# A change to a kernel

A Trainium2 kernel in Tile. Each change is traced through the code before it is run; then its result is given, and at the end why.

## The inputs

From the reference program:

~~~python
kernel_name = 'mk_sandwich_d2_jaxref_r4_1eff1b'
~~~

The reference program's inputs, by name, type and shape:

~~~text
L0_attn_x: float32 [8, 1024, 256]
L0_attn_Wq1: float32 [256, 256]
L0_attn_Wq2: float32 [256, 256]
L0_attn_Wk1: float32 [256, 256]
L0_attn_Wk2: float32 [256, 256]
L0_attn_Wv: float32 [256, 512]
L0_attn_Wo: float32 [512, 256]
L0_attn_lq1: float32 [16, 16]
L0_attn_lk1: float32 [16, 16]
L0_attn_lq2: float32 [16, 16]
L0_attn_lk2: float32 [16, 16]
L0_ffn_W1: float32 [1024, 256]
L0_ffn_b1: float32 [1024]
L0_ffn_W2: float32 [256, 1024]
L0_ffn_b2: float32 [256]
L1_attn_W1: float32 [256, 512]
L1_attn_b1: float32 [512]
L1_attn_W2: float32 [256, 256]
L1_attn_b2: float32 [256]
L1_attn_conv_shared_weight: float32 [16, 15]
L1_ffn_gate_w: float32 [16, 256]
L1_ffn_gate_b: float32 [16]
L1_ffn_We1: float32 [16, 256, 128]
L1_ffn_be1: float32 [16, 128]
L1_ffn_We2: float32 [16, 128, 256]
L1_ffn_be2: float32 [16, 256]
L1_ffn_We3: float32 [16, 256, 128]
L1_ffn_be3: float32 [16, 128]
L1_ffn_ws1: float32 [256, 256]
L1_ffn_bs1: float32 [256]
L1_ffn_ws2: float32 [256, 256]
L1_ffn_bs2: float32 [256]
L1_ffn_ws3: float32 [256, 256]
L1_ffn_bs3: float32 [256]
~~~

## The kernel

This version passes the check below. Parts that the changes do not touch are left out, as marked.

~~~python
import math
from contextlib import ExitStack
import concourse.bass as bass
import concourse.tile as tile
from concourse import mybir
from concourse.bass import ds
from concourse.masks import make_causal_mask, make_identity
from concourse._compat import with_exitstack
F32 = mybir.dt.float32
BF16 = mybir.dt.bfloat16
F32R = mybir.dt.float32r
I32 = mybir.dt.int32
U32 = mybir.dt.uint32
AF = mybir.ActivationFunctionType
ALU = mybir.AluOpType
AX = mybir.AxisListType
PSUM = bass.MemoryType.PSUM
P = 128
EPS = 1e-5
LAM_INIT = 0.8 - 0.6 * math.exp(-0.3 * 11)
NEG = -1e30
@with_exitstack
# ... lines 23 to 31 left out
):
    nc = tc.nc
    B, T, D = x.shape
    NB = T // P
    ND = D // P
    H, HD = lq1.shape
    VD = 2 * HD
    HC = P // VD
    NHC = H // HC
    FF = F1.shape[0]
    NF = FF // P
    TAPS = cw.shape[1]
    PAD = TAPS // 2
    E = gate_w.shape[0]
    NG = 4
    TG = 512
    GB = TG // P
    NGRP = T // TG
    const = ctx.enter_context(tc.tile_pool(name="const", bufs=1))
    small = ctx.enter_context(tc.tile_pool(name="small", bufs=3))
    dram = ctx.enter_context(tc.tile_pool(name="dram", bufs=1, space=bass.MemoryType.DRAM))
    x1 = dram.tile([B, T, D], F32, name="x1")
    f1d = dram.tile([P, ND, FF], F32, name="f1d")
    f2d = dram.tile([P, NF, D], F32, name="f2d")
    wall = dram.tile([E, P, 3 * D + 2], F32, name="wall")
    zd = dram.tile([B * T, D], F32, name="zd")
    xnd = [dram.tile([n * T, D], F32, name=f"xnd{k}") for k, n in enumerate((2, 2, 2, 1, 1))]
    yd = [
        dram.tile([(2 * n * NB + E - 1) * P, D], F32, name=f"yd{k}") for k, n in enumerate((2, 2, 2, 1, 1))
    ]
    ident = const.tile([P, P], F32, name="ident")
    make_identity(nc, ident)
    ident16 = const.tile([P, P], BF16, name="ident16")
    nc.vector.tensor_copy(ident16, ident)
    causal = const.tile([P, P], F32, name="causal")
    make_causal_mask(nc, causal, mask_val=NEG)
    ones = const.tile([P, P], F32, name="ones")
    nc.vector.memset(ones, 1.0)
    nhalf = const.tile([P, H], F32, name="nhalf")
    nc.vector.memset(nhalf, -0.5)
    NH = cw.shape[0]
    WB = 2 * P
    skew_rows = dram.tile([NH, P * WB], F32, name="skew")
# ... lines 75 to 78 left out
    def inv_std(var, n, tag):
        ve = small.tile([P, n], F32, tag=f"ve{tag}", name="ve")
        nc.gpsimd.tensor_scalar(ve, var, EPS, 1.0, ALU.add, ALU.mult)
        rstd = small.tile([P, n], F32, tag=f"rstd{tag}", name="rstd")
        nc.gpsimd.tensor_tensor(rstd, ve, nhalf[:, :n], ALU.pow)
        return rstd
    def ln_transposed(xb, n0, dst, c0, work, psum, xn_tag="xn", psum_tag="pt", xn_bufs=None):
        st = small.tile([P, GB, 6], F32, tag="lnst", name="lnst")
        mv = small.tile([P, GB, 2], F32, tag="lnmv", name="lnmv")
# ... lines 88 to 92 left out
        xn = work.tile([P, GB, D], F32, tag=xn_tag, name="xn", bufs=xn_bufs)
        for n in range(GB):
            nc.vector.tensor_scalar(
                xn[:, n, :], xb[:, n0 + n, :], mv[:, n, 0:1], rstd[:, n : n + 1],
                ALU.subtract, ALU.mult,
            )
        for dc in range(ND):
            pt = psum.tile([P, TG], F32, tag=psum_tag, name="pt")
# ... lines 101 to 108 left out
    def ln_halves(xb, n0, hi, lo, work, psum):
        st = small.tile([P, GB, 6], F32, tag="lnst", name="lnst")
        mv = small.tile([P, GB, 2], F32, tag="lnmv", name="lnmv")
# ... lines 112 to 116 left out
        xn = work.tile([P, GB, D], F32, tag="xn", name="xn")
# ... lines 118 to 122 left out
        for dc in range(ND):
            pt = psum.tile([P, TG], F32, tag="pt", name="pt")
            for n in range(GB):
                nc.tensor.transpose(
                    pt[:, n * P : (n + 1) * P], xn[:, n, dc * P : (dc + 1) * P], ident
                )
            nc.scalar.copy(hi[:, dc, :], pt)
            nc.vector.tensor_tensor(lo[:, dc, :], pt, hi[:, dc, :].bitcast(F32), ALU.subtract)
    def add_normed(y, xs, work, store=None):
        st = small.tile([P, 6], F32, tag="arst", name="arst")
        nc.vector.bn_stats(st, y)
        mv = small.tile([P, 2], F32, tag="armv", name="armv")
        nc.vector.bn_aggr(mv, st)
        rstd = inv_std(mv[:, 1:2], 1, "ar")
        yn = work.tile([P, D], F32, tag="yn", name="yn")
        nc.vector.tensor_scalar(yn, y, mv[:, 0:1], rstd, ALU.subtract, ALU.mult)
        nc.gpsimd.tensor_tensor(xs, xs, yn, ALU.add)
        if store is not None:
            nc.sync.dma_start(store, xs)
    nrow = NF + C1.shape[1] // P + 2 * E + 2 * (ws1.shape[1] // P)
    biasT = const.tile([P, nrow], F32, name="biasT")
    col = {}
    right = [ExitStack() for _ in range(3)]
    def on_right(k, name, bufs, **kw):
        return right[k].enter_context(tc.tile_pool(name=name, bufs=bufs, side="right", **kw))
# ... lines 148 to 153 left out
    with ExitStack() as L:
        wp = L.enter_context(tc.tile_pool(name="attn_w", bufs=1))
        p1 = L.enter_context(tc.tile_pool(name="attn_1", bufs=1))
        p2 = L.enter_context(tc.tile_pool(name="attn_2", bufs=2))
        p3 = L.enter_context(tc.tile_pool(name="attn_3", bufs=3))
        ps_s = L.enter_context(tc.tile_pool(name="ps_s", bufs=3, space=PSUM))
        ps_v = L.enter_context(tc.tile_pool(name="ps_v", bufs=1, space=PSUM))
        causal16 = wp.tile([P, GB, P], BF16, name="causal16")
        for n in range(GB):
            nc.vector.tensor_copy(causal16[:, n, :], causal)
        NQ = H // 2
        VC = VD - 1
        def pm_tile(name):
            return ps_m.tile([P, 512], F32, tag="pm", name=name)
        WQ = r1.tile([P, ND, NQ // 2, 2, 4, HD], F32, name="WQ")
        WK = r1.tile([P, ND, NQ // 2, 2, 4, HD], F32, name="WK")
        scale = 1.0 / math.sqrt(HD)
        for m, (wq, wk) in enumerate(((Wq1, Wk1), (Wq2, Wk2))):
            for w, dst, s in ((wq, WQ, scale), (wk, WK, 1.0)):
                stage = p2.tile([P, ND, D], F32, tag="e", bufs=4, name="stage")
# ... lines 174 to 183 left out
        WV = r1.tile([P, ND, H, VD], F32, name="WV")
        nc.scalar.dma_start(WV.rearrange("p c h v -> p c (h v)"), Wv.rearrange("(c p) e -> p c e", p=P))
        for dc in range(ND):
            vm = small.tile([P, H], F32, tag="hmu", name="vm")
            nc.vector.tensor_reduce(vm, WV[:, dc, :, :], AX.X, ALU.add)
            nc.vector.tensor_scalar_mul(vm, vm, 1.0 / VD)
            nc.vector.tensor_tensor(
                WV[:, dc, :, :], WV[:, dc, :, :],
                vm.unsqueeze(2).to_broadcast([P, H, VD]), ALU.subtract,
            )
        WO = q1.tile([P, NHC, D], F32, name="WO")
        nc.scalar.dma_start(WO, Wo.rearrange("(c p) e -> p c e", p=P))
        ones_r = const.tile([P, P], F32R, name="ones_r")
        nc.vector.tensor_copy(ones_r, ones)
        lam_e = []
        for n, (lq, lk) in enumerate(((lq1, lk1), (lq2, lk2))):
            a = q2.tile([P, H, HD], F32, tag="w2", name="lama")
            c = q2.tile([P, H, HD], F32, tag="w2", name="lamb")
            for t, src in ((a, lq), (c, lk)):
                nc.sync.dma_start(
                    t.rearrange("p h d -> p (h d)"),
                    src.rearrange("h d -> (h d)").partition_broadcast(P),
                )
            nc.vector.tensor_mul(a, a, c)
            s = p1.tile([P, H], F32, tag="lams", name="lams")
            nc.vector.tensor_reduce(s, a, AX.X, ALU.add)
            e = p1.tile([P, H], F32, tag=f"lame{n}", name="lame")
            nc.scalar.activation(e, s, AF.Exp)
            lam_e.append(e)
        nlam = const.tile([P, H], F32, name="nlam")
        nc.vector.tensor_sub(nlam, lam_e[1], lam_e[0])
        nc.vector.tensor_scalar_add(nlam, nlam, -LAM_INIT)
        def bias_columns():
            rows = q2.tile([nrow, P], F32, tag="w2", name="brows")
# ... lines 218 to 224 left out
            ):
                n = ap.shape[0]
                nc.sync.dma_start(rows[at : at + n, :], ap)
                col[name] = at
                at += n
            pt = pm_tile("pt")
            nc.tensor.transpose(pt[:, :nrow], rows, ident[:nrow, :nrow])
            nc.vector.tensor_copy(biasT, pt[:, :nrow])
        now, waiting, count = [0], [], [0]
        def lazily(fn, columns, first, due):
            count[0] += 1
            waiting.append((now[0] + due, count[0], now[0] + first, columns, fn))
        def catch_up(room):
            for item in sorted(waiting):
                due, _, first, columns, fn = item
                if first <= now[0] and (due <= now[0] or columns <= room):
                    waiting.remove(item)
                    room -= columns
                    fn()
        xnTs, Vs, Os, quads, maxima = {}, {}, {}, {}, {}
        def ln_group(b, g):
            xa = r2.tile([P, GB, D], F32, tag="xa", name="xa")
# ... lines 247 to 249 left out
            st = small.tile([P, GB, 6], F32, tag="lnst", name="lnst")
            mv = small.tile([P, GB, 2], F32, tag="lnmv", name="lnmv")
            rstd = []
            def stats(n):
                nc.vector.bn_stats(st[:, n, :], xa[:, n, :])
            def power():
                for n in range(GB):
                    nc.vector.bn_aggr(mv[:, n, :], st[:, n, :])
                rstd.append(inv_std(mv[:, :, 1], GB, "ln"))
            def normalize(n):
                nc.vector.tensor_scalar(
                    xa[:, n, :], xa[:, n, :], mv[:, n, 0:1], rstd[0][:, n : n + 1],
                    ALU.subtract, ALU.mult,
                )
# ... lines 264 to 269 left out
            xnT = r2.tile([P, ND, TG], F32, tag=f"xnT{g}", bufs=1, name="xnT")
# ... lines 271 to 279 left out
        def values(b, n):
            V = p2.tile([P, H, VD], F32, tag="V", bufs=15, name="V")
# ... lines 282 to 293 left out
        def queries_keys(b, a):
            for W, k, g in ((WK, "K", 0), (WQ, "Q", 0), (WQ, "Q", 1), (WK, "K", 1)):
                C = r1.tile([P, 2, TG], F32R, tag=f"{k}C{g}", name=f"{k}C")
                compact[b, a, k, g] = C
                w = TG // 2 if g == 0 and W is WQ else TG
                raw = r1.tile([P, TG], F32, tag="raw", name="raw")
                for t0 in range(0, TG, w):
                    tok = slice(t0, t0 + w)
                    pq = pm_tile("pq")
                    for dc in range(ND):
# ... lines 304 to 317 left out
        def spread_rows(b, c, k, g):
            src = compact[b, c // 2, k, g]
            dst = p3.tile([P, 2, TG], F32R, tag=f"{k}{g}", bufs=2 + (k == "QK"[1 - g]), name=k)
            quads.setdefault((b, c), {})[k, g] = dst
            for p in range(2):
                rows = slice(64 * (c % 2) + 32 * p, 64 * (c % 2) + 32 * p + 32)
                d = dst[:, p, :].bitcast(F32).rearrange("(r s) t -> r s t", s=4)
                for s in range(4):
                    half = s % 2 if k == "Q" else s // 2
                    nc.sync.dma_start(d[:, s, :], src[rows, half, :].bitcast(F32))
            yield
        def max_rows(b, c):
            nmx, low, high = maxima.pop((b, c))
            hl = p2.tile([P, 4, 2, NB], F32R, tag="hl", name="hl")
            nc.vector.tensor_tensor(nmx[:, :, 1:], nmx[:, :, 1:], low[:, :, 1:], ALU.min)
            nc.vector.tensor_tensor(
                nmx[:, :, GB + 1 :], nmx[:, :, GB + 1 :], high[:, :, 1:], ALU.min
            )
            nc.vector.tensor_copy(hl[:, :, 0, :], nmx)
            nc.vector.tensor_tensor(hl[:, :, 1, :], nmx, hl[:, :, 0, :].bitcast(F32), ALU.subtract)
            yield
            pt = pm_tile("pt")
            nc.tensor.transpose(
                pt[: 8 * NB, :P], hl.bitcast(F32).rearrange("p m s i -> p (m s i)"), ident
            )
            mt = p2.tile([8 * NB, P], F32, tag="mt", name="mt")
            nc.scalar.copy(mt, pt[: 8 * NB, :P])
            M = p2.tile([P, T], F32R, tag="M", name="M")
            for m in range(4):
                for s in range(2):
                    r0 = (2 * m + s) * NB
                    nc.sync.dma_start(
                        M[32 * m + s : 32 * m + s + 1, :].bitcast(F32), mt[r0 : r0 + NB, :]
                    )
            quads[b, c]["M"] = M
            yield
        def attn_out(b, g):
            O, done = Os.pop((b, g)), []
            def head_norm(n):
                o = O[:, n, :, :]
                sq = q2.tile([P, H, VD], F32, tag="w2", name="hsq")
                var = small.tile([P, H], F32, tag="hvar", name="hvar")
                rstd = []
                def squares():
                    nc.vector.tensor_reduce(o[:, :, VC], o[:, :, :VC], AX.X, ALU.add, negate=True)
                    lazily(lambda: nc.scalar.activation(sq, o, AF.Square), 0, 1, 1)
                    lazily(variance, 700, 2, 3)
                def variance():
                    nc.vector.tensor_reduce(var, sq, AX.X, ALU.add)
                    nc.vector.tensor_scalar_mul(var, var, 1.0 / VD)
                    rstd.append(inv_std(var, H, "h"))
                    lazily(scale, 700, 2, 2)
                def scale():
                    nc.vector.tensor_scalar_mul(rstd[0], rstd[0], 1.0 - LAM_INIT)
                    nc.vector.tensor_tensor(
                        o, o, rstd[0].unsqueeze(2).to_broadcast([P, H, VD]), ALU.mult
                    )
                    done.append(n)
                lazily(squares, 600, (0, 1, 3, 6)[n], (0, 3, 5, 10)[n])
            for n in range(GB):
                head_norm(n)
            yield
            for n in range(GB):
                pt = pm_tile("pt")
                assert n in done
                of = O[:, n, :, :].rearrange("p h v -> p (h v)")
                for c in range(NHC):
                    nc.tensor.transpose(
                        pt[:, c * P : (c + 1) * P], of[:, c * P : (c + 1) * P], ident
                    )
                mT = q3.tile([P, NHC, P], F32, tag="mT", name="mT")
                nc.scalar.copy(mT.rearrange("p c q -> p (c q)"), pt)
                merged[b, g * GB + n] = mT
                yield
        merged = {}
        def project(b, i):
            xr = q2.tile([P, D], F32, tag="xr", name="xr")
# ... lines 395 to 401 left out
            y = q2.tile([P, D], F32, tag="y", name="y")
            nc.scalar.copy(y, py[:, :D])
            mv = small.tile([P, 2], F32, tag="armv", name="armv")
            rstd = []
            def stats():
                st = small.tile([P, 6], F32, tag="arst", name="arst")
                nc.vector.bn_stats(st, y)
                nc.vector.bn_aggr(mv, st)
                rstd.append(inv_std(mv[:, 1:2], 1, "ar"))
                lazily(add, 400, 1, 3)
            def add():
                nc.vector.tensor_scalar(y, y, mv[:, 0:1], rstd[0], ALU.subtract, ALU.mult)
                nc.gpsimd.tensor_tensor(xr, xr, y, ALU.add)
                nc.sync.dma_start(x1[b, i * P : (i + 1) * P, :], xr)
            lazily(stats, 600, 1, 3)
            yield
        def ternary(W, dst, tag):
            rows, cols = W.shape[0] // P, W.shape[1] // P
            src = [(r, c) for r in range(rows) for c in range(0, cols, 2)]
            ab = small.tile([P, len(src)], F32, tag=f"tab{tag}", bufs=1, name="tern_ab")
            hs = small.tile([P, 1], F32, tag=f"ths{tag}", bufs=1, name="tern_hs")
            nhs = small.tile([P, 1], F32, tag=f"tnhs{tag}", bufs=1, name="tern_nhs")
            def load(n):
                r, c = src[n]
                w = r1.tile([P, 2 * P], F32, tag="tw", name="tern_w")
                nc.sync.dma_start(w, W[r * P : (r + 1) * P, c * P : (c + 2) * P])
                return w
# ... lines 429 to 437 left out
            s1 = small.tile([P, 1], F32, tag="tern_s", bufs=1, name="tern_s")
# ... lines 439 to 441 left out
            sc = small.tile([P, 1], F32, tag=f"tsc{tag}", bufs=1, name="tern_sc")
# ... lines 443 to 448 left out
            def signs(n):
                w = load(n)
                lo = r1.tile([P, 2 * P], F32, tag="tlo", name="tern_lo")
                wt = r1.tile([P, 2 * P], F32, tag="tt", name="tern_t")
                def compare():
                    nc.vector.tensor_scalar(lo, w, nhs, None, ALU.is_lt)
                    nc.vector.scalar_tensor_tensor(wt, w, hs, lo, ALU.is_gt, ALU.subtract)
                lazily(compare, 800, 1, 1)
                return wt
            wt = signs(0)
            yield
            for n, (r, c) in enumerate(src):
# ... lines 461 to 465 left out
                to = r1.tile([P, 2, P], F32, tag="tlo", name="tern_o")
# ... lines 467 to 471 left out
        def filters():
            fw = p1.tile([NH, TAPS], F32, name="fw")
            nc.sync.dma_start(fw, cw)
            fm = p1.tile([NH, 1], F32, name="fm")
            fs = p1.tile([NH, 1], F32, name="fs")
            fg = r1.tile([P, WB], F32, tag="tlo", name="fg")[:NH, :]
# ... lines 478 to 495 left out
        def expert_rows(e):
            for k, W in ((0, We1), (D, We3)):
                nc.sync.dma_start(
                    wall[e, :, k : k + D].rearrange("p (c i) -> p c i", c=ND),
                    W[e].rearrange("(c p) i -> p c i", p=P),
                )
            nc.sync.dma_start(wall[e, :, 2 * D : 3 * D], We2[e])
            for k, c in ((3 * D, "e1"), (3 * D + 1, "e3")):
                nc.sync.dma_start(wall[e, :, k : k + 1], biasT[:, col[c] + e : col[c] + e + 1])
            yield
        order = [(b, c) for b in range(B) for c in range(NQ)]
        units = [
# ... lines 508 to 514 left out
            [(7, 512, 384), (5, 512, 128)],
            [(i, i * P, P) for i in range(GB, NB)],
            [],
        ]
# ... lines 519 to 521 left out
        NS_ = len(blocks)
        assert len(units) == NS_ and NB == 2 * GB and TG == 512
        assert sorted(p for u in units for p in u) == sorted(
            (i, k0, w) for i in range(NB) for k0, w in [(i * P, P)] + [
                (k, min(512, i * P - k)) for k in range(0, i * P, 512)
            ]
# ... lines 528 to 531 left out
        LEAD = NS_ + 4
        def score_banks():
            return ps_s.tile([P, 2, 512], F32, tag="sc", name="sc")
        def max_scores(u, p):
            b, c = order[u // NS_]
            parts = units[u % NS_]
            quad = quads[b, c]
            if u % NS_ == 0 and p == 0:
                maxima[b, c] = tuple(
                    p2.tile([P, 4, n], F32, tag=f"nmx{k}", name="nmx")
                    for k, n in enumerate((NB, NB, NB - GB))
                )
            if not parts:
                return
            diag = parts[0][1] == parts[0][0] * P
            sc = score_banks()
            if diag:
                for r in range(2):
                    nc.tensor.matmul(
                        sc[:, r, :], ident16, causal16.rearrange("p n q -> p (n q)"),
                        start=True, stop=False,
                    )
            at_ = 0
            for i, k0, w in parts:
                for r in range(2):
                    rows = slice(64 * r, 64 * r + 64)
                    nc.tensor.matmul(
                        sc[:, r, at_ : at_ + w],
                        quad["Q", i // GB][rows, p, (i % GB) * P : (i % GB + 1) * P],
                        quad["K", k0 // TG][rows, p, k0 % TG : k0 % TG + w],
                        start=not diag, stop=(not diag or i == parts[-1][0]),
                    )
                at_ += w
            maps = slice(2 * p, 2 * p + 2)
            if diag:
                i = parts[0][0]
                nc.vector.tensor_reduce(
                    maxima[b, c][0][:, maps, i : i + GB],
                    sc.rearrange("p m (n q) -> p m n q", q=P), AX.X, ALU.max, negate=True,
                )
                return
            at_ = 0
            for i, k0, w in parts:
                k = 1 if k0 == 0 else 2
                nc.vector.tensor_reduce(
                    maxima[b, c][k][:, maps, i if k == 1 else i - GB],
                    sc[:, :, at_ : at_ + w], AX.X, ALU.max, negate=True,
                )
                at_ += w
        def step_parts(t):
            g, kbs = blocks[t % NS_]
            at_ = 0
            for kb in kbs:
                q0 = max(0, (kb - GB * g) * P)
                yield kb, at_, q0
                at_ += TG - q0
        def exponentials(t, p):
            b, c = order[t // NS_]
            g = blocks[t % NS_][0]
            quad = quads[b, c]
            sc = score_banks()
            cols = diag = 0
            for kb, at_, q0 in step_parts(t):
                w = TG - q0
                qs = slice(g * TG + q0, (g + 1) * TG)
                for r in range(2):
                    rows = slice(64 * r, 64 * r + 64)
                    nc.tensor.matmul(
                        sc[:, r, at_ : at_ + w],
                        quad["K", kb // GB][rows, p, (kb % GB) * P : (kb % GB + 1) * P],
                        quad["Q", g][rows, p, q0:],
                        start=True, stop=False,
                    )
                for r in range(2):
                    rows = slice(64 * p + 32 * r, 64 * p + 32 * r + 2)
                    nc.tensor.matmul(
                        sc[:, r, at_ : at_ + w], ones_r[rows, :], quad["M"][rows, qs],
                        start=False, stop=True,
                    )
                cols = at_ + w
                diag += kb >= GB * g
            e = p2.tile([P, 2, TG], F32, tag="e", bufs=4, name="e")
            nc.scalar.activation(e[:, :, :cols], sc[:, :, :cols], AF.Exp)
            for k in range(diag):
                sq = e[:, :, k * P : (k + 1) * P]
# ... lines 617 to 623 left out
        def products(t, es):
# ... lines 625 to 627 left out
            if kbs[0] == 0:
                accs[t // NS_, g] = ps_v.tile([P, TG], F32, tag="acc", name="acc")
            acc = accs[t // NS_, g]
            for kb, at_, q0 in step_parts(t):
                for r in range(4):
                    nc.tensor.matmul(
                        acc[32 * r : 32 * r + 32, q0:], Vs[b, kb][:, 2 * c + r // 2, :],
                        es[r // 2][:, r % 2, at_ : at_ + TG - q0],
                        start=(kb == 0), stop=(last and kb == kbs[-1]),
                    )
            if last:
                oT = p2.tile([P, TG], F32, tag="oT", bufs=1, name="oT")
                nc.scalar.copy(oT, acc)
                accs[t // NS_, g] = oT
        def combine(n, g):
            b, c = order[n]
            if c == 0:
                Os[b, g] = q2.tile([P, GB, H, VD], F32, tag=f"O{g}", name="O")
# ... lines 646 to 649 left out
            op = p2.tile([P, GB, 4, VD], F32, tag="op", bufs=2, name="op")
            nc.scalar.copy(op.rearrange("p n m v -> p (n m v)"), pt)
            def maps():
                r = p2.tile([P, GB, 4], F32, tag="r", name="r")
# ... lines 654 to 670 left out
        def at(n, s, it):
            plan.setdefault(n * NS_ + s, []).append(it)
        def spread(it, places):
            for n, s in places:
                at(n, s, it)
        def later(make, *args):
            def run():
                yield from make(*args)
            return run()
        NQT = len(order)
# ... lines 681 to 715 left out
        before = [None]
# ... lines 717 to 733 left out
        def outputs_left(t):
            while t <= max(plan) or waiting:
                step(t)
                yield
                t += 1
        free_at = total - 2 * NS_ + 2
        with tc.manual_schedule():
            bias_columns()
            for t in range(min(plan), total + 6):
                if t == free_at:
                    right[1].close()
                    f1 = on_right(2, "ffn_1", 1)
                    F1T = f1.tile([P, ND, FF], F32R, name="F1T")
                    F2T = f1.tile([P, NF, D], F32R, name="F2T")
# ... lines 748 to 752 left out
    xpool = ctx.enter_context(tc.tile_pool(name="x", bufs=1, reuse_waits="tile"))
    X = []
    for b in range(B):
        xb = xpool.tile([P, NB, D], F32, tag=f"x{b}", name=f"x{b}")
        X.append(xb)
    def load_x(b):
        half = NB // 2
        for h in range(2):
            nc.sync.dma_start(
                X[b][:, h * half : (h + 1) * half, :],
                x1[b, h * half * P : (h + 1) * half * P, :].rearrange("(n p) d -> p n d", p=P),
            )
    load_x(0)
    lw = ctx.enter_context(tc.tile_pool(name="late_w", bufs=1))
    FB2 = lw.tile([P, D], F32, name="FB2")
    nc.sync.dma_start(FB2, fb2.partition_broadcast(P))
    C1s = lw.tile([P, ND, 2 * D], F32, name="C1s")
    nc.sync.dma_start(C1s, C1.rearrange("(c p) e -> p c e", p=P))
    C2s = lw.tile([P, ND, D], F32, name="C2s")
    nc.sync.dma_start(C2s, C2.rearrange("(c p) e -> p c e", p=P))
    band = lw.tile([P, cw.shape[0], P], F32, name="band")
    nc.sync.dma_start(band, skewed)
    ones_r2 = lw.tile([2, P], F32R, name="ones_r2")
    nc.vector.tensor_copy(ones_r2, ones[:2, :])
    CB1r = lw.tile([2, 2 * D], F32R, name="CB1r")
    CB2r = lw.tile([2, D], F32R, name="CB2r")
    def conv_biases():
        for bias, r in ((cb1, CB1r), (cb2, CB2r)):
            n = bias.shape[0]
            raw = q2.tile([1, n], F32, tag="w2", name="cbraw")
            hi = q2.tile([1, n], F32R, tag="w2", name="cbhi")
            lo = q3.tile([1, n], F32R, tag="mT", name="cblo")
# ... lines 785 to 791 left out
    S1 = lw.tile([P, ND, ws1.shape[1]], F32, name="S1")
    S3 = lw.tile([P, ND, ws1.shape[1]], F32, name="S3")
    NS = ws2.shape[0] // P
    S2 = lw.tile([P, NS, D], F32, name="S2")
    EB2 = lw.tile([E + 1, D], F32, name="EB2")
    GBs = lw.tile([P, E], F32, name="GBs")
    gw = lw.tile([E, D], F32, name="gw")
    gwT = lw.tile([P, ND, E], F32, name="gwT")
    def load_experts():
        nc.gpsimd.dma_start(S1, ws1.rearrange("(c p) e -> p c e", p=P))
        nc.gpsimd.dma_start(S3, ws3.rearrange("(c p) e -> p c e", p=P))
        nc.gpsimd.dma_start(S2, ws2.rearrange("(c p) e -> p c e", p=P))
        nc.gpsimd.dma_start(EB2[:E, :], be2)
        nc.gpsimd.dma_start(EB2[E : E + 1, :], bs2.rearrange("(o d) -> o d", o=1))
        nc.gpsimd.dma_start(GBs, gate_b.partition_broadcast(P))
        nc.gpsimd.dma_start(gw, gate_w)
    with ExitStack() as L:
        ps_t = L.enter_context(tc.tile_pool(name="fps_t", bufs=1, space=PSUM))
        ps_h = L.enter_context(tc.tile_pool(name="fps_h", bufs=2, space=PSUM))
        ps_y = L.enter_context(tc.tile_pool(name="fps_y", bufs=4, space=PSUM))
        NQF = B * NGRP
        normed_, inner_, outer_ = {}, {}, {}
        def group_norm(q):
            b, n0 = q // NGRP, (q % NGRP) * GB
            st = f2.tile([P, GB, 6], F32, tag="flst", name="lnst")
            mv = f2.tile([P, GB, 2], F32, tag="flmv", name="lnmv")
# ... lines 818 to 824 left out
            xn = f1.tile([P, GB, D], F32, tag="xn", name="xn")
# ... lines 826 to 831 left out
            hi = f2.tile([P, ND, TG], F32R, tag="xh", name="xh")
            lo = f2.tile([P, ND, TG], F32R, tag="xl", name="xl")
            normed_[q] = (hi, lo)
            for dc in range(ND):
                pt = ps_t.tile([P, TG], F32, tag="pt", name="pt")
# ... lines 837 to 843 left out
        def first(k):
            q, f = divmod(k, NF)
            ph = ps_h.tile([P, TG], F32, tag="ph", name="ph")
# ... lines 847 to 854 left out
            gl = f2.tile([P, TG], F32, tag="gl", name="gl")
            nc.scalar.activation(gl, ph, AF.Gelu, bias=fb, scale=1.0)
            hh = f3.tile([P, TG], F32R, tag="hh", name="hh")
            nc.scalar.activation(hh, ph, AF.Gelu, bias=fb, scale=1.0)
            inner_[k] = (hh, gl)
        def low_half(k):
            hh, gl = inner_[k]
            hl = f2.tile([P, TG], F32R, tag="hl", name="hl")
            nc.vector.tensor_tensor(hl, gl, hh.bitcast(F32), ALU.subtract)
            inner_[k] = (hh, hl)
        def second(k):
            q, f = divmod(k, NF)
            if f == 0:
                outer_[q] = [ps_y.tile([P, 2, D], F32, tag="py", name="py") for _ in range(2)]
# ... lines 869 to 878 left out
        def group_sums(q, j):
            y = f1.tile([P, 2, D], F32, tag="y", name="y")
            st = f3.tile([P, 2, 6], F32, tag="frst", name="arst")
            mv = f3.tile([P, 2, 2], F32, tag="frmv", name="armv")
# ... lines 883 to 924 left out
        def others():
            yield from outputs_left(total + 6)
            load_x(B - 1)
            load_experts()
            yield
            yield from conv_biases()
# ... lines 931 to 940 left out
    with ExitStack() as L:
        p1 = L.enter_context(tc.tile_pool(name="last_1", bufs=1, reuse_waits="tile"))
        p2 = L.enter_context(tc.tile_pool(name="last_2", bufs=2, reuse_waits="tile"))
        ps_t = L.enter_context(tc.tile_pool(name="lps_t", bufs=2, space=PSUM))
        ps_h = L.enter_context(tc.tile_pool(name="lps_h", bufs=3, space=PSUM))
        ps_y = L.enter_context(tc.tile_pool(name="lps_y", bufs=3, space=PSUM))
        spans = [(b, 2) for b in range(0, B - 2, 2)] + [(B - 2, 1), (B - 1, 1)]
        group_of = {b: g for g, (b0, n) in enumerate(spans) for b in range(b0, b0 + n)}
        MB = 2 * NB
        ML = 2 * MB + E - 1
        EG = E // NG
        pt = ps_t.tile([P, TG], F32, tag="pt", name="pt")
# ... lines 953 to 957 left out
        tri = p1.tile([P, NG, NG], F32, name="tri")
# ... lines 959 to 961 left out
        rev = p1.tile([P, E], F32, name="rev")
        for e in range(E):
            nc.vector.memset(rev[:, e : e + 1], float(E - e))
        ahead = p1.tile([P, P], F32, name="ahead")
# ... lines 966 to 969 left out
        def ramp(n, step, base, each, name):
            i = p1.tile([P, P], I32, tag="ramp", name="ramp")[:, :n]
            nc.gpsimd.iota(i, pattern=[[step, n]], base=base, channel_multiplier=each)
            f = p1.tile([P, n], F32, name=name)
            nc.vector.tensor_copy(f, i)
            return f
# ... lines 976 to 978 left out
        def bc(a, n):
            return a.unsqueeze(2).to_broadcast([P, a.shape[1], n])
        def layer_stats(xb, n0):
            st = small.tile([P, GB, 6], F32, tag="lnst", name="lnst")
            mv = small.tile([P, GB, 2], F32, tag="lnmv", name="lnmv")
            for n in range(GB):
                nc.vector.bn_stats(st[:, n, :], xb[:, n0 + n, :])
            for n in range(GB):
                nc.vector.bn_aggr(mv[:, n, :], st[:, n, :])
            return mv
        def layer_norm(xb, n0, mv, rstd):
            xn = p2.tile([P, GB, D], F32, tag="xn", name="xn")
            for n in range(GB):
                nc.vector.tensor_scalar(
                    xn[:, n, :], xb[:, n0 + n, :], mv[:, n, 0:1], rstd[:, n : n + 1],
                    ALU.subtract, ALU.mult,
                )
            return xn
        def turned(xn, dst):
            for dc in range(ND):
                pt = ps_t.tile([P, TG], F32, tag="pt", name="pt")
                for n in range(GB):
                    nc.tensor.transpose(
                        pt[:, n * P : (n + 1) * P], xn[:, n, dc * P : (dc + 1) * P], ident
                    )
                nc.scalar.copy(dst[:, dc, :], pt)
                yield
        normed = {}
        def conv_norm(b):
            xnT = normed[b] = p2.tile([P, ND, T], F32, tag="cxT", name="cxT")
            for g in range(NGRP):
                mv = layer_stats(X[b], g * GB)
                yield
                rstd = inv_std(mv[:, :, 1], GB, "ln")
                yield
                xn = layer_norm(X[b], g * GB, mv, rstd)
                yield
                yield from turned(xn, xnT[:, :, g * TG : (g + 1) * TG])
# ... lines 1017 to 1022 left out
        gated = [p1.tile([P, D // 32 + 1, 64], F32, name=f"gated{k}") for k in range(2)]
        halves = [p1.tile([P, 2, D + 32], F32, name=f"halves{k}") for k in range(2)]
        for t_ in gated + halves:
            nc.gpsimd.memset(t_, 0.0)
        def conv(b, after):
            xnT = normed.pop(b)
            cT = p1.tile([P, ND, T], F32, tag="cT", name="cT")
            NW = len(windows)
            ys = {}
            def gate_columns(w):
                i0 = windows[w][0]
                ph = ps_h.tile([P, 2, D], F32, tag="ph", name="ph")
                pf = ph.rearrange("p s d -> p (s d)")
                for dc in range(ND):
                    nc.tensor.matmul(
                        pf, xnT[:, dc, i0 : i0 + P], C1s[:, dc, :], start=(dc == 0), stop=False
                    )
                nc.tensor.matmul(pf, ones_r2, CB1r, start=False, stop=True)
                ag = halves[w % 2]
                nc.scalar.activation(ag[:, 1, 16 : D + 16], ph[:, 1, :], AF.Tanh, scale=0.5)
                nc.scalar.copy(ag[:, 0, 16 : D + 16], ph[:, 0, :])
            def gate_product(w):
                a, g = (halves[w % 2][:, k, :].rearrange("p (q c) -> p q c", c=32) for k in range(2))
                nc.vector.scalar_tensor_tensor(
                    gated[w % 2][:, :, :32], g, 1.0, a, ALU.add, ALU.mult
                )
            def taps(w):
                i0, o0, o1 = windows[w]
                xg = gated[w % 2].rearrange("p q c -> p (q c)")
                pc = ps_y.tile([P, ND, D], F32, tag="py", name="pc")
# ... lines 1053 to 1063 left out
            def project_(n):
                py = ps_y.tile([P, 512], F32, tag="py", name="py")
                for a in range(ND):
                    nc.tensor.matmul(
                        py[:, :D], cT[:, a, n * P : (n + 1) * P], C2s[:, a, :],
                        start=(a == 0), stop=False,
                    )
                nc.tensor.matmul(py[:, :D], ones_r2, CB2r, start=False, stop=True)
                y = p1.tile([P, D], F32, tag="cy", bufs=3, name="cy")
                nc.scalar.copy(y, py[:, :D])
                ys[n] = [y]
            def moments(n):
                st = small.tile([P, 6], F32, tag="cvst", name="arst")
                nc.vector.bn_stats(st, ys[n][0])
                mv = small.tile([P, 2], F32, tag="cvmv", name="armv")
                nc.vector.bn_aggr(mv, st)
                ys[n].append(mv)
            def power(n):
                ys[n].append(inv_std(ys[n][1][:, 1:2], 1, "cv"))
            def add(n):
                y, mv, rstd = ys.pop(n)
                nc.vector.tensor_scalar(y, y, mv[:, 0:1], rstd, ALU.subtract, ALU.mult)
                nc.vector.tensor_tensor(X[b][:, n, :], X[b][:, n, :], y, ALU.add)
# ... lines 1087 to 1112 left out
        def gates(b):
            g = group_of[b]
            b0, n = spans[g]
            if b == b0:
                groups[g] = {
                    "blocks": n * NB,
                    "pick": [
                        p2.tile([P, MB, E], F32, tag=f"pick{r}", name="pick") for r in range(2)
                    ],
                    "w": [
                        p2.tile([P, MB], F32, tag=f"w{r}", bufs=3, name="w") for r in range(2)
                    ],
                    "M": p1.tile([P, MB, E], F32, tag="M", name="M"),
# ... lines 1126 to 1128 left out
        def gate_part(b, G, s, nb):
# ... lines 1130 to 1138 left out
            xnT = p1.tile([P, ND, TG], F32, tag="xnT", name="xnT")
            yield from turned(xn, xnT)
            pl = ps_t.tile([P, TG], F32, tag="pt", name="pl")
# ... lines 1142 to 1149 left out
            def t(shape, tag):
                return p2.tile(shape, F32, tag=f"g_{tag}", name=f"g_{tag}")
# ... lines 1152 to 1226 left out
            pc = ps_t.tile([P, TG], F32, tag="pt", name="pc")
            for n in range(GB):
                nc.tensor.transpose(pc[: E + 1, n * P : (n + 1) * P], cb[:, n, :], ident)
            cbT = p1.tile([E + 1, TG], F32, tag="cbT", name="cbT")
            nc.scalar.copy(cbT, pc[: E + 1, :])
            yield
            for n in range(GB):
                tok = slice(n * P, (n + 1) * P)
                py = ps_y.tile([P, 512], F32, tag="py", name="py")
# ... lines 1236 to 1240 left out
                z = p1.tile([P, D], F32, tag="z", bufs=2, name="z")
# ... lines 1242 to 1246 left out
        def shared(xnT, j):
            ps = []
            for W in (S1, S3):
                ph = ps_h.tile([P, TG], F32, tag="ph", name="ph")
# ... lines 1251 to 1257 left out
            sl = p1.tile([P, TG], F32, tag="sl", name="sl")
            nc.scalar.activation(sl, ps[0], AF.Silu, bias=biasT[:, b1 : b1 + 1], scale=1.0)
            hT = p1.tile([P, TG], F32, tag=f"hs{j}", name="hs")
            nc.scalar.activation(hT, ps[1], AF.Identity, bias=biasT[:, b3 : b3 + 1], scale=1.0)
            return hT, sl
        def shared_product(hT, sl):
            nc.vector.tensor_tensor(hT, hT, sl, ALU.mult)
            return hT
        widths = {}
        def route(g, G):
            NGB = G["blocks"]
            LT = 2 * NGB + E - 1
            M = G["M"][:, :NGB, :]
            def t(shape, tag, dt=F32):
                pool = p1 if dt == F32 else p2
                n = shape[1] * (shape[2] if len(shape) > 2 else 1)
                w = widths.setdefault(tag, n)
                bufs = None if dt == F32 else 3
                a = pool.tile([P, w], dt, tag=f"r_{tag}", bufs=bufs, name=f"r_{tag}")[:, :n]
                if len(shape) == 2:
                    return a
                return a.rearrange("p (a b) -> p a b", b=shape[2])
            pr = ps_h.tile([P, 2, NGB * E], F32, tag="ph", name="pr")
# ... lines 1281 to 1344 left out
            pi = ps_y.tile([P, 512], F32, tag="py", name="pi")
            each = 2
            made = []
            def one_hot(k0):
                A = p2.tile([P, each, P], F32, tag="r_A", name="r_A")
# ... lines 1350 to 1353 left out
                C = p2.tile([P, each, ML], F32, tag="r_C", name="r_C")[:, :, :LT]
# ... lines 1355 to 1361 left out
            for k0 in range(0, 2 * NGB + each, each):
                if k0 < 2 * NGB:
                    made.append(one_hot(k0))
                if k0 > 0:
                    A, C = made.pop(0)
# ... lines 1367 to 1374 left out
        tiles = {}
        def fetch_tokens(g, i):
            G = groups[g]
            xs = p1.tile([P, D], F32, tag="xs", bufs=3, name="xs")
            nc.gpsimd.indirect_dma_start(
                out=xs, out_offset=None, in_=xnd[g],
                in_offset=bass.IndirectOffsetOnAxis(ap=G["token"][:, i : i + 1], axis=0),
                bounds_check=G["blocks"] * P - 1, oob_is_err=False,
            )
            tiles[g, i] = [xs]
        def fetch_weights(g, i):
            wt = p1.tile([P, wall.shape[2]], F32, tag="wt", bufs=4, name="wt")
            e = nc.sync.value_load(
                groups[g]["expert"][0:1, i : i + 1], min_val=0, max_val=E - 1
            )
            nc.sync.dma_start(wt, wall[ds(e, 1), :, :].rearrange("o p f -> p (o f)"))
            tiles[g, i].append(wt)
        def turn(g, i):
            xs = tiles[g, i][0]
            pt = ps_t.tile([P, TG], F32, tag="pt", name="pt")
            for dc in range(ND):
                nc.tensor.transpose(
                    pt[:, dc * P : (dc + 1) * P], xs[:, dc * P : (dc + 1) * P], ident
                )
            xT = p1.tile([P, D], F32, tag="xT", bufs=2, name="xT")
            nc.scalar.copy(xT, pt[:, :D])
            tiles[g, i][0] = xT
        def inner(g, i):
            xT, wt = tiles[g, i]
            ph = ps_h.tile([P, 2, D], F32, tag="ph", name="ph")
# ... lines 1405 to 1411 left out
            h = p1.tile([P, 2, P], F32, tag="th", bufs=2, name="th")
# ... lines 1413 to 1419 left out
        def tile_product(g, i):
            h = tiles[g, i][0]
            hT = p1.tile([P, P], F32, tag="thT", bufs=2, name="thT")
            nc.vector.tensor_tensor(hT, h[:, 0, :], h[:, 1, :], ALU.mult)
            tiles[g, i][0] = hT
        def outer(g, i):
            hT, wt = tiles.pop((g, i))
            py = ps_y.tile([P, 512], F32, tag="py", name="py")
            nc.tensor.matmul(py[:, :D], hT, wt[:, 2 * D : 3 * D], start=True, stop=True)
            y = p1.tile([P, D], F32, tag="ty", bufs=2, name="ty")
            nc.scalar.copy(y, py[:, :D])
            nc.scalar.dma_start(yd[g][i * P : (i + 1) * P, :], y)
        def expert_tiles(g):
            LT = 2 * groups[g]["blocks"] + E - 1
            stages = (
                (0, outer), (1, tile_product), (2, inner), (3, turn),
                (4, fetch_weights), (6, fetch_tokens),
            )
            for i in range(-6, LT):
                for d, stage in stages:
                    if 0 <= i + d < LT:
                        stage(g, i + d)
                yield
        def collect(g, n):
            G = groups[g]
            rows = []
            for r in range(2):
                y = p1.tile([P, D], F32, tag=f"gy{r}", bufs=2, name="gy")
# ... lines 1448 to 1453 left out
            z = p1.tile([P, D], F32, tag="gz", bufs=4, name="gz")
# ... lines 1455 to 1461 left out
            st = small.tile([P, 6], F32, tag="arst", name="arst")
            nc.vector.bn_stats(st, z)
            mv = small.tile([P, 2], F32, tag="armv", name="armv")
# ... lines 1465 to 1472 left out
        def collected(g):
            NGB = groups[g]["blocks"]
            its = [collect(g, n) for n in range(NGB)]
            for k in range(NGB + 3):
                for n in range(k - 3, k + 1):
                    if 0 <= n < NGB:
                        next(its[n], None)
                yield
        def weave(*streams):
            todo = [[0, n, it] for it, n in streams]
            while todo:
                s = min(todo, key=lambda s: s[0] / s[1])
                s[0] += 1
                if next(s[2], todo) is todo or s[0] == s[1]:
                    todo.remove(s)
        def chain(*its):
            for it in its:
                yield from it()
        def later_(make, g):
            yield from make(g) if make is not route else route(g, groups[g])
        def count_tiles(g):
            return 2 * spans[g][1] * NB + E + 5
        def count_route(g):
            return 9 + 8 * spans[g][1]
# ... lines 1497 to 1531 left out
_INS = [
# ... lines 1533 to 1540 left out
def _build(inputs):
# ... lines 1542 to 1547 left out
    for name in _INS:
        a = _np.ascontiguousarray(inputs[name])
        arrays[f"in_{name}_dram"] = a
        args.append(
            nc.dram_tensor(
# ... lines 1553 to 1556 left out
    args.append(
        nc.dram_tensor(
# ... lines 1559 to 1564 left out
def kernel(**inputs):
    from concourse.bass_utils import run_bass_kernel_spmd as _run
    nc, arrays = _build(inputs)
    r = _run(nc, [arrays], core_ids=[0])
    return r.results[0]["out_0_dram"]
~~~

## The check

Each version is built for the chip and then run in the instruction-level simulator with its race detector on. The run must end, and the outputs must be finite and agree with the reference within bounds. A version can fail by a data race, a semaphore race, a deadlock, NaN or inf, wrong values, a read of memory that it has not written, or a refusal by the build. The simulator fills memory that was never written with NaN and refuses most reads of bytes that still belong to an earlier tile. Tile gives a tile its slot at its first write; tiles of one tag take their slots in the order in which the code first writes them, while other ready work may be reordered; a deadlock over slots is found when the kernel is built. The race detector takes semaphore waits and drains, with what follows from them, as order. Queue order serves between TensorE's matmuls and transposes, except in the row-tile case below; on another engine it does not order a compute instruction's write after an earlier compute instruction's read, whatever the distance. It also counts as data races, when nothing orders them, two engines on one PSUM bank and 32-partition quadrant, reads included; two matmuls from different row tiles of one tiling mode into one bank and quadrant; and two Pool instructions in which different Q7 cores both read or both write the same 16 partitions, the cores being counted from each operand's start partition. A wait on an engine's compute instruction covers its earlier compute instructions. Most reads of SBUF or PSUM bytes last written under another tensor's name are refused, padding included.

## Change 1, to the kernel above

~~~diff
--- before.py
+++ after.py
@@ -61,10 +61,6 @@
     ]
     ident = const.tile([P, P], F32, name="ident")
     make_identity(nc, ident)
-    ident16 = const.tile([P, P], BF16, name="ident16")
-    nc.vector.tensor_copy(ident16, ident)
-    causal = const.tile([P, P], F32, name="causal")
-    make_causal_mask(nc, causal, mask_val=NEG)
     ones = const.tile([P, P], F32, name="ones")
     nc.vector.memset(ones, 1.0)
     nhalf = const.tile([P, H], F32, name="nhalf")
@@ -158,9 +154,17 @@
         p3 = L.enter_context(tc.tile_pool(name="attn_3", bufs=3))
         ps_s = L.enter_context(tc.tile_pool(name="ps_s", bufs=3, space=PSUM))
         ps_v = L.enter_context(tc.tile_pool(name="ps_v", bufs=1, space=PSUM))
-        causal16 = wp.tile([P, GB, P], BF16, name="causal16")
-        for n in range(GB):
-            nc.vector.tensor_copy(causal16[:, n, :], causal)
+        whole = p2.tile([P, 2, P], F32, tag="e", bufs=4, name="whole")
+        make_causal_mask(nc, whole[:, 0, :], mask_val=NEG)
+        nc.vector.tensor_copy(whole[:, 1, :], ident)
+        parts_ = p2.tile([P, 2, 2, P], F32, tag="e", bufs=4, name="parts")
+        for r in range(2):
+            for k in range(2):
+                nc.sync.dma_start(
+                    parts_[64 * r : 64 * r + 64, :, k, :], whole[64 * k : 64 * k + 64, :, :]
+                )
+        masks = wp.tile([P, 2, 2, P], F32R, name="masks")
+        nc.vector.tensor_copy(masks, parts_)
         NQ = H // 2
         VC = VD - 1
         def pm_tile(name):
@@ -184,7 +188,7 @@
         WV = r1.tile([P, ND, H, VD], F32, name="WV")
         nc.scalar.dma_start(WV.rearrange("p c h v -> p c (h v)"), Wv.rearrange("(c p) e -> p c e", p=P))
         for dc in range(ND):
-            vm = small.tile([P, H], F32, tag="hmu", name="vm")
+            vm = small.tile([P, H], F32, tag="hvar", name="vm")
             nc.vector.tensor_reduce(vm, WV[:, dc, :, :], AX.X, ALU.add)
             nc.vector.tensor_scalar_mul(vm, vm, 1.0 / VD)
             nc.vector.tensor_tensor(
@@ -193,8 +197,19 @@
             )
         WO = q1.tile([P, NHC, D], F32, name="WO")
         nc.scalar.dma_start(WO, Wo.rearrange("(c p) e -> p c e", p=P))
-        ones_r = const.tile([P, P], F32R, name="ones_r")
-        nc.vector.tensor_copy(ones_r, ones)
+        chosen = wp.tile([P, 2, P], F32R, name="chosen")
+        Ms = [p1.tile([P, T], F32R, tag=f"M{k}", name="M") for k in range(2)]
+        for p in range(2):
+            mine = small.tile([P, 1], F32, tag="mine", name="mine")
+            nc.vector.tensor_reduce(
+                mine, ident.rearrange("p (h w) -> p h w", h=2)[:, :, 2 * p : 2 * p + 2], AX.XY,
+                ALU.add,
+            )
+            nc.vector.tensor_scalar(chosen[:, p, :], ones, mine, None, ALU.mult)
+            nc.vector.tensor_scalar(
+                Ms[p].rearrange("p (n q) -> p n q", q=P),
+                ones.unsqueeze(1).to_broadcast([P, NB, P]), 0.0, None, ALU.mult,
+            )
         lam_e = []
         for n, (lq, lk) in enumerate(((lq1, lk1), (lq2, lk2))):
             a = q2.tile([P, H, HD], F32, tag="w2", name="lama")
@@ -328,7 +343,7 @@
             yield
         def max_rows(b, c):
             nmx, low, high = maxima.pop((b, c))
-            hl = p2.tile([P, 4, 2, NB], F32R, tag="hl", name="hl")
+            hl = p2.tile([P, 4, 2, NB], F32R, tag="hl", bufs=1, name="hl")
             nc.vector.tensor_tensor(nmx[:, :, 1:], nmx[:, :, 1:], low[:, :, 1:], ALU.min)
             nc.vector.tensor_tensor(
                 nmx[:, :, GB + 1 :], nmx[:, :, GB + 1 :], high[:, :, 1:], ALU.min
@@ -340,15 +355,13 @@
             nc.tensor.transpose(
                 pt[: 8 * NB, :P], hl.bitcast(F32).rearrange("p m s i -> p (m s i)"), ident
             )
-            mt = p2.tile([8 * NB, P], F32, tag="mt", name="mt")
+            mt = p2.tile([8 * NB, P], F32, tag="mt", bufs=1, name="mt")
             nc.scalar.copy(mt, pt[: 8 * NB, :P])
-            M = p2.tile([P, T], F32R, tag="M", name="M")
+            M = Ms[(b * NQ + c) % 2]
             for m in range(4):
                 for s in range(2):
-                    r0 = (2 * m + s) * NB
-                    nc.sync.dma_start(
-                        M[32 * m + s : 32 * m + s + 1, :].bitcast(F32), mt[r0 : r0 + NB, :]
-                    )
+                    r0, r1_ = (2 * m + s) * NB, 64 * (m % 2) + 2 * (m // 2) + s
+                    nc.sync.dma_start(M[r1_ : r1_ + 1, :].bitcast(F32), mt[r0 : r0 + NB, :])
             quads[b, c]["M"] = M
             yield
         def attn_out(b, g):
@@ -546,11 +559,14 @@
             diag = parts[0][1] == parts[0][0] * P
             sc = score_banks()
             if diag:
-                for r in range(2):
-                    nc.tensor.matmul(
-                        sc[:, r, :], ident16, causal16.rearrange("p n q -> p (n q)"),
-                        start=True, stop=False,
-                    )
+                for k in range(2):
+                    for r in range(2):
+                        rows = slice(64 * r, 64 * r + 64)
+                        nc.tensor.matmul(
+                            sc[:, r, :].rearrange("p (n q) -> p n q", q=P), masks[rows, 1, k, :],
+                            masks[rows, 0, k, :].unsqueeze(1).to_broadcast([64, GB, P]),
+                            start=(k == 0), stop=False,
+                        )
             at_ = 0
             for i, k0, w in parts:
                 for r in range(2):
@@ -603,9 +619,9 @@
                         start=True, stop=False,
                     )
                 for r in range(2):
-                    rows = slice(64 * p + 32 * r, 64 * p + 32 * r + 2)
+                    rows = slice(64 * r, 64 * r + 64)
                     nc.tensor.matmul(
-                        sc[:, r, at_ : at_ + w], ones_r[rows, :], quad["M"][rows, qs],
+                        sc[:, r, at_ : at_ + w], chosen[rows, p, :], quad["M"][rows, qs],
                         start=False, stop=True,
                     )
                 cols = at_ + w
~~~

### Trace

1. Hunks in order.
- Consts `ident16`, `causal` go.
- `whole`, `parts_` (tag `"e"`, `bufs=4`) and `masks` (`wp`, F32R [P,2,2,P]) replace `causal16`.
- `vm` moves from tag `hmu` to `hvar`, same [P,H].
- `ones_r` goes; `chosen` (`wp`), `Ms` (`p1`, tags M0/M1) and `mine` (`small`) come.
- `hl` and `mt` drop to `bufs=1`.
- `M` becomes `Ms[(b * NQ + c) % 2]` with new rows.
- The diagonal mask matmuls in `max_scores` become four with K=64.
- The max matmuls in `exponentials` become K=64 on `chosen`.

2. Shapes. `acc[32 * r : 32 * r + 32]` takes VD columns, so VD=32 and HD=16; `WB = 2 * P` and the expert rearrangements fit D=256, so H=16, NQ=8, ND=2. `units` and `assert NB == 2 * GB` give NB=8, T=1024.

3. Are `whole` and `parts_` fully written? `make_causal_mask` fills `whole[:, 0, :]`, and the copy of `ident` fills `whole[:, 1, :]`. The DMAs run r,k = (0,0),(0,1),(1,0),(1,1). For (1,0) they write `parts_[64:128, :, 0, :]` from `whole[0:64]`, [64,2,128] both sides. All four blocks of each half are covered, so the copy to `masks` reads no NaN. The helper now gets a [P,P] slice instead of a tile. It is still 128 partitions with unit step, and Pool writes SBUF, which is legal. Tile puts waits between the Pool and Vector writes, the DMAs and the copy.

4. Can tag `"e"` stall? First writes go whole, parts_, then four `stage` tiles. The fifth tile can take the slot of `whole`, whose last readers are the four DMAs coded before it; the sixth can take that of `parts_`, whose last reader is the `masks` copy. Both lie earlier in the code, so no cycle forms. The slot size stays the maximum, [P,2,512] F32 = 4096 B; `whole` takes 1024 B and `parts_` 2048 B.

5. Mask arithmetic. Partition 64r+j of `masks` holds, at index k, row 64k+j of causal (index 0) and of identity (index 1). The k=0 product gives causal rows 0..63 in output partitions 0..63 and zero below; k=1 adds rows 64..127. Their sum is causal[m,n], repeated GB times by the step-0 broadcast of the moving operand. The output view is [128,4,128] = 512 columns, one bank. -1e30 survives F32R rounding as a huge finite number, and 0 times it is 0. Both operands are F32R SBUF starting at partition 64r; legal.

6. Do the flags hold? For bank r: k=0 has `start=True`, k=1 `start=False`, then the score matmuls have `start=not diag` = False and stop at the last part. r=0 and r=1 are different banks of `sc`, as each [512] F32 is 2 KiB, so the interleaved start of r=1 does not clear bank 0's bits. The Trainium skill's PSUM page confines the clearing to the one bank holding the output.

7. Row tiles. The check counts different row tiles of one tiling mode into a bank and quadrant. In diagonal `max_scores`, bank 0 receives only rows 0..63 and bank 1 only rows 64..127, from masks and scores alike. In `exponentials`, scores use `slice(64 * r, 64 * r + 64)` and now so does the max term, so bank r keeps row tile r. The next user of the slot follows the readers of the old tile. No pair from two row tiles meets.

8. Is the selection right? `ident` viewed as [128,2,64] and cut to columns 2p:2p+2 is summed over XY: partition k gets 1 when k mod 64 is 2p or 2p+1. Thus `chosen[:, 0]` has ones in rows 0,1,64,65 and `chosen[:, 1]` in 2,3,66,67. `max_rows` writes m=0 to rows 0,1; m=1 to 64,65; m=2 to 2,3; m=3 to 66,67. The consumer for (p,r) wants m=2p+r, the old row 64p+32r = 32m; the new row is 64r+2p+s. For p=1, r=0 that is 2,3 = m 2. Every case matches, and s=0,1 sum high and low halves as before.

9. Rows 4..63 and 68..127 of `M`: who writes them? The `tensor_scalar` by 0.0 over [P,8,128] fills each `Ms[p]` wholly under its own name. Rows of the other p are multiplied by a zero in `chosen`. Could they be unwritten? They are zero or finite maxima, since all eight DMAs of a `max_rows` are in one stretch. So no 0·NaN. The source `mt[r0 : r0 + 8, :]` has 1024 elements for one row of T=1024.

10. A persistent `M` could be overwritten before it is read. Indices alternate 0,1,0,1 along `order`. Before, tag `M` with two slots required M(n)'s readers to be done before M(n+2)'s DMA. Under `manual_schedule` this needs those readers issued first. By numbers: `LEAD = NS_ + 4` suggests that n's exponentials end near step (n+2)·NS_+3, while scores of n+2 end only at (n+3)·NS_. M(n) at about (n+1)·NS_ precedes its first use at (n+1)·NS_+4. With more than four blocks per NS_ the overwrite comes later in code, and Tile adds the write-after-read wait. The exact placements are in omitted `step` and plan lines; the old two-slot limit supports the same order.

11. `hl` and `mt` with one slot. `hl` is written, then read by the transpose after one yield; `mt` is read by eight DMAs at once. The next `max_rows` comes about NS_ steps later, so each slot's readers precede the new write in code. For the slot of `mt`, the ACT copy waits only on earlier DMAs. No cycle.

12. `hvar` takes `vm` for two trips, each released by the `WV` subtraction, long before `head_norm` writes `var`. Shape [P,16] is equal.

13. Space. Added: masks 2048, chosen 1024, mine 3·32 = 96, total 3168 B. Removed: causal16 1024, ident16 256, causal 512, ones_r 512, hl 256, mt 512, hmu 3·64 = 192, total 3264 B. `Ms` 2·4096 replaces `M` 2·4096. The net is 96 B less, so what fitted still fits.

14. Operand legality. `tensor_scalar` with pointer `mine` [P,1] F32 is legal on Vector; the reduce writes F32, so no low-precision accumulation. `M` is an F32R tile, filled by F32 DMA of values from `hl` already rounded. Vector writes `mine` and reads it next, with a Tile wait.

15. Removed names. Printed lines have no remaining `ident16`, `causal`, `causal16` or `ones_r`; `ones_r2` comes from `ones`. Lines 617 to 623 and other omitted parts cannot be checked, and the verdict does not rest on them.

16. Weighing. No fault was found. The riskiest new access is the 64-row read of the persistent `M`, closed by the full zero fill and by `r1_ = 64 * (m % 2) + 2 * (m // 2) + s` agreeing with `chosen`. Row tiles become uniform per bank and the space needed falls by 96 B. The forecast is that the version should pass, with residual risk in reuse order and the omitted lines.

Verdict before the run: it passes the check (chance of passing: 85 in 100).

### Result

The version passed the check. It also gave the right result on a Trainium2 chip.

## Why change 1 passed

A near version failed with a data race:

~~~text
PsumBankConflict: PSUM bank conflict (core 0): PE WRITE(sc_412) and the earlier PE WRITE(sc_412) both use PSUM bank 2, partitions 0-31, and nothing orders them: the earlier instruction is PE instruction #54 and engine PE is only synchronized with PE instructions through #49. PSUM collision: two Tensor Engine matmuls from different row tiles (stationary operands at SBUF partitions 0 and 64, tiling mode 64x128) write the same PSUM bank quadrant (partitions 0-127 and 0-127) without ordering. The PE array runs different row tiles of one tiling mode concurrently; on trn2 this is NRT error 1004 (PSUM_COLLISION) at 4 or more fp32 columns per matmul and silently wrong sums at 1-2 columns.
[cut]
~~~

From that version to this one (the hunks that bear on the fault; 3 others are left out):

~~~diff
--- before.py
+++ after.py
@@ -62,6 +62,4 @@
     ident = const.tile([P, P], F32, name="ident")
     make_identity(nc, ident)
-    ident_r = const.tile([P, P], F32R, name="ident_r")
-    nc.vector.tensor_copy(ident_r, ident)
     ones = const.tile([P, P], F32, name="ones")
     nc.vector.memset(ones, 1.0)
@@ -157,8 +155,15 @@
         ps_s = L.enter_context(tc.tile_pool(name="ps_s", bufs=3, space=PSUM))
         ps_v = L.enter_context(tc.tile_pool(name="ps_v", bufs=1, space=PSUM))
-        causal_r = wp.tile([P, P], F32R, name="causal_r")
-        causal = p2.tile([P, P], F32, tag="e", bufs=4, name="causal")
-        make_causal_mask(nc, causal, mask_val=NEG)
-        nc.vector.tensor_copy(causal_r, causal)
+        whole = p2.tile([P, 2, P], F32, tag="e", bufs=4, name="whole")
+        make_causal_mask(nc, whole[:, 0, :], mask_val=NEG)
+        nc.vector.tensor_copy(whole[:, 1, :], ident)
+        parts_ = p2.tile([P, 2, 2, P], F32, tag="e", bufs=4, name="parts")
+        for r in range(2):
+            for k in range(2):
+                nc.sync.dma_start(
+                    parts_[64 * r : 64 * r + 64, :, k, :], whole[64 * k : 64 * k + 64, :, :]
+                )
+        masks = wp.tile([P, 2, 2, P], F32R, name="masks")
+        nc.vector.tensor_copy(masks, parts_)
         NQ = H // 2
         VC = VD - 1
@@ -557,8 +562,8 @@
                 for k in range(2):
                     for r in range(2):
-                        rows = slice(64 * (r ^ k), 64 * (r ^ k) + 64)
+                        rows = slice(64 * r, 64 * r + 64)
                         nc.tensor.matmul(
-                            sc[:, r, :].rearrange("p (n q) -> p n q", q=P), ident_r[rows, :],
-                            causal_r[rows, :].unsqueeze(1).to_broadcast([64, GB, P]),
+                            sc[:, r, :].rearrange("p (n q) -> p n q", q=P), masks[rows, 1, k, :],
+                            masks[rows, 0, k, :].unsqueeze(1).to_broadcast([64, GB, P]),
                             start=(k == 0), stop=False,
                         )
~~~

The easiest place to break is the split causal mask in `max_scores`. Each score bank `sc[:, r, :]` is later written by matmuls on rows `slice(64 * r, 64 * r + 64)`. Its mask needs all 128 identity and causal rows, yet must not use the other row tile. The line that keeps this is `rows = slice(64 * r, 64 * r + 64)`, with `masks[rows, 1, k, :]` and `masks[rows, 0, k, :]`. The DMAs into `parts_` put both 64-row halves, indexed by k, into each partition half, so k picks data and never the row tile.

The near version kept `ident_r` and `causal_r` in their natural partitions and used `64 * (r ^ k)`. For r=0 that is rows 0 at k=0 and 64 at k=1, both into one bank. The message reports exactly such operands, "SBUF partitions 0 and 64, tiling mode 64x128", in one bank of `sc_412`. The pair is likely the k=0 and k=1 mask matmuls of one r; the message does not print their source lines.

The deciding rule is in the message, in the check's text and in the Trainium skill's PSUM page: different row tiles of one tiling mode must not write one bank and quadrant unordered. In `exponentials`, the scores and the `chosen` matmul also keep bank r to row tile r.

The trace in hindsight. Step 7 decided it: bank r keeps row tile r in the diagonal masks, the scores and the max term. Step 5 supports it, since both k halves sum to the full mask. Recounted, step 13 gives 3168 B added and 3264 B removed, and step 8's rows 0,1,64,65 and 2,3,66,67 match `r1_`.

Step 10 rested on left-out plan and `step` lines and on an inference from `LEAD`; the pass settles that the reuse of `Ms` works in this build. Step 16 ranked the persistent `M` as riskiest, but the near version failed at the row tiles instead.

To carry over. When a full-height matmul is split into 64-row pieces that accumulate in one PSUM bank, list the stationary start partition of every matmul into that bank. Where both halves of the contraction are needed, check that the data has been moved so that all pieces use one row tile, or that a wait or an explicit drain orders the pieces from different row tiles.
